# A change to a kernel

A Trainium2 kernel in raw Bass. Each change is traced through the code before it is run; then its result is given, and at the end why.

## The inputs

From the reference program:

~~~python
kernel_name = 'mk_flamingo_gated_d2_seqx_r8_b63ef2'
~~~

The reference program's inputs, by name, type and shape:

~~~text
x: float32 [8, 256, 256]
ctx_2048: float32 [8, 64, 256]
g_xattn: float32 [2]
g_ffn: float32 [2]
L0_xattn_Wq: float32 [256, 256]
L0_xattn_Wg: float32 [256, 256]
L0_xattn_bg: float32 [256]
L0_xattn_Wkv: float32 [512, 256]
L0_xattn_Wo: float32 [256, 256]
L0_ffn_router_w: float32 [8, 256]
L0_ffn_w_gate: float32 [8, 256, 176]
L0_ffn_w_up: float32 [8, 256, 176]
L0_ffn_w_down: float32 [8, 176, 256]
L0_ffn_sw_gate: float32 [256, 704]
L0_ffn_sw_up: float32 [256, 704]
L0_ffn_sw_down: float32 [704, 256]
L0_ffn_shared_gate_w: float32 [256]
L1_xattn_Wq: float32 [256, 256]
L1_xattn_bq: float32 [256]
L1_xattn_Wkv: float32 [256, 512]
L1_xattn_bkv: float32 [512]
L1_xattn_Wp: float32 [256, 256]
L1_xattn_bp: float32 [256]
L1_ffn_router_w: float32 [16, 256]
L1_ffn_gate_w: float32 [16, 176, 256]
L1_ffn_up_w: float32 [16, 176, 256]
L1_ffn_down_w: float32 [16, 256, 176]
L1_ffn_shared_gate_w: float32 [704, 256]
L1_ffn_shared_up_w: float32 [704, 256]
L1_ffn_shared_down_w: float32 [256, 704]
L1_ffn_se_gate_w: float32 [1, 256]
~~~

## The kernel

This version passes the check below. Parts that the changes do not touch are left out, as marked.

~~~python
import math
from contextlib import ExitStack
import concourse.bass as bass
from concourse import mybir
F32 = mybir.dt.float32
F16 = mybir.dt.float16
I16 = mybir.dt.int16
I32 = mybir.dt.int32
U32 = mybir.dt.uint32
ACT = mybir.ActivationFunctionType
ALU = mybir.AluOpType
AX = mybir.AxisListType.X
P = 128
D = 256
C = D // P
# ... lines 16 to 23 left out
class Count:
    def __init__(self, sem, start):
        self.sem, self.start = sem, start
def gated_flamingo(nc, a, out):
    T = a["x"].shape[0]
    NT = T // P
# ... lines 30 to 34 left out
    EG = a["gu0"].shape[2]
    EI = EG // 2
# ... lines 37 to 42 left out
    E = (a["gu0"].shape[0], a["gu1"].shape[0])
    TOPK = (2, 4)
    NG = tuple(((T * TOPK[l] + E[l] * (P - 1)) // P + 1) // 2 for l in range(2))
    NS = tuple(2 * n for n in NG)
    PK = tuple(D + E[l] for l in range(2))
    HW = 16.0
    xw = [nc.dram_tensor(f"token_table_{l}", [T + P, PK[l]], F32, kind="Internal").ap() for l in range(2)]
    ys = [nc.dram_tensor(f"slot_table_{l}", [NS[l] * P, D], F32, kind="Internal").ap() for l in range(2)]
    with ExitStack() as ctx:
        def sb(name, shape, dt=F32):
            return ctx.enter_context(nc.sbuf_tensor("sb_" + name, shape, dt))
        def sem(name):
            return ctx.enter_context(nc.semaphore(name))
        PS = ctx.enter_context(nc.psum_tensor("PS", [P, 8, 512], F32))
        x_sb = sb("x_sb", [P, NT, D])
# ... lines 58 to 69 left out
        wqp = sb("wqp", [P, 2, C, 2 * D], F16)
        wkv = sb("wkv", [P, 2, C, 2 * D], F16)
        rw = [sb(f"rw{l}", [P, 2, C, E[l] + 1], F16) for l in range(2)]
        ctxT = sb("ctxT_hl", [P, 2, C, CTX], F16)
        EXP_COLS = 16 * (2 * C * EG + 2 * 2 * D)
        region = sb("region", [P, EXP_COLS], F16)
        reg32 = region[:, :].bitcast(F32)
        half = EXP_COLS // 2
        GU = (region[:, half:half + 8 * 4 * EG // 1].rearrange("p (e h c n) -> p e h c n", e=8, h=2, c=C),
              region[:, 0:16 * 4 * EG].rearrange("p (e h c n) -> p e h c n", e=16, h=2, c=C))
        DN = (region[:, half + 8 * 4 * EG:EXP_COLS].rearrange("p (e h c n) -> p e h c n", e=8, h=2, c=2),
              region[:, 16 * 4 * EG:EXP_COLS].rearrange("p (e h c n) -> p e h c n", e=16, h=2, c=2))
        sgu = sb("sgu", [P, 2, C, SG], F16)
        sdn = sb("sdn", [P, 2, SFULL + 1, D], F16)
        stg = sb("stg", [P, 4, 2 * EG])
# ... lines 85 to 110 left out
        low32 = reg32[:, 6144:half // 2].rearrange("p (r n) -> p r n", n=512)
# ... lines 112 to 115 left out
        bg = reg32[0:LO_ROW + 1, 5700:5700 + D]
        bg_hi = reg32[0:LO_ROW + 1, 5956:5956 + D // 2].bitcast(F16)
# ... lines 118 to 126 left out
        place = sb("place", [P, 4, NT], U32)
        idf32 = w0_as_f32[:, 2400:2400 + max(NS)]
        bst2 = sb("bst2", [P, 2, 2, 16])
        tga = sb("tga", [P, 2])
# ... lines 131 to 164 left out
        def at_least(eng, s, base, n):
            if isinstance(base, int) and base + n <= 0:
                return
            assert isinstance(base, int) or n > 0, "a wait on a register's value has to be positive"
            if isinstance(s, Count):
                s, n = s.sem, n + s.start
            if isinstance(base, int):
                if base + n > 0:
                    eng.wait_ge(s, base + n)
            else:
                eng.wait_ge(s, base + n)
# ... lines 176 to 178 left out
        brow32 = xnf[0:LO_ROW + 1, 0:3, :]
        brow_hi = xnf[0:LO_ROW + 1, 4:6, :].rearrange("p t d -> p (t d)").bitcast(F16)[:, 0:3 * D].rearrange("p (n d) -> p n d", d=D)
        w0f, w1f, ctxf = reg32[:, 0:2560], reg32[:, 2560:4608], reg32[:, 4608:5632]
        w0v = w0f.rearrange("p (c n) -> p c n", c=C)
        W0_PARTS = (slice(2 * D, 4 * D), slice(0, 2 * D), slice(4 * D, 5 * D))
        w1v = w1f.rearrange("p (c n) -> p c n", c=C)
        rwf = [reg32[:, 5632:5632 + C * 9], reg32[:, 5664:5664 + C * 17]]
        def inside(base, s, lo, hi):
            return not isinstance(base, int) or lo <= base + s < hi
        def bc(ap, n):
            return ap.unsqueeze(len(ap.shape)).broadcast_to(list(ap.shape) + [n])
        kv_ps = sem("kv_ps"); kv_parts = sem("kv_parts"); kv_k = sem("kv_k"); kv_kh = sem("kv_kh")
        kv_kl = sem("kv_kl"); sum_ps = sem("sum_ps"); sum_f = sem("sum_f"); sum_hi = sem("sum_hi")
        nm_ready = sem("nm_ready"); rows_ready = sem("rows_ready")
        a_xn = sem("a_xn"); a_xT = sem("a_xT"); a_xh = sem("a_xh"); a_xl = sem("a_xl"); a_qg = sem("a_qg")
        a_act = sem("a_act"); a_phi = sem("a_phi"); a_phih = sem("a_phih"); a_phil = sem("a_phil")
        a_nd = sem("a_nd"); a_og = sem("a_og"); a_ogT = sem("a_ogT"); a_ogh = sem("a_ogh")
        a_ogl = sem("a_ogl"); a_out = sem("a_out"); a_x = sem("a_x")
        la_e, la_r, la_phi, la_att, la_og = (low32[:, i] for i in range(5))
        la_t = (low32[:, 5], low32[:, 6])
        la_z = sm[:, 0:2, :]
        la_x = [(wkh[:, 2 * u], wkh[:, 2 * u + 1]) for u in range(2)]
        la_ph, la_pl, la_oh, la_ol = (wkh[:, 4 + i] for i in range(4))
        def stats(*tiles):
            nc.vector.drain()
            for n, t in enumerate(tiles):
                nc.vector.bn_stats(bst[:, n, :], x_sb[:, t, :])
            nc.vector.drain()
            for n, t in enumerate(tiles):
                nc.vector.bn_aggr(mv[:, t, :], bst[:, n, :])
        def stats_end(first, end):
# ... lines 210 to 216 stand in the diff
                for n, (i, j) in enumerate(HL):
                    last = nc.tensor.matmul(out_, lhs(i, c), rhs(j, c), start=(c == 0 and n == 0 and not begun),
                                            stop=(c == C - 1 and n == 2 and not more))
            return last
        def bias_rows(out_, rows, skip=False):
            return nc.tensor.matmul(out_, ones_h[:, :], rows, start=False, stop=True, skip_group_check=skip)
        KSH = SFULL + 1
        BLK = T // 512
        NSH = BLK * KSH
        HALF = KSH
        HR = 4
        def both(name, *first):
            s = sem(name)
            return Count(s, 0), Count(s, first[0])
        r_xn = both("r_xn", NT // 2)
        r_xT = both("r_xT", NT // 2)
        r_xh = both("r_xh", NT // 2)
        r_xl = both("r_xl", NT // 2)
        r_lg = both("r_lg", NT // 2)
        r_lgc = both("r_lgc", NT // 2)
        r_xd = both("r_xd", NT // 2)
        r_nm = both("r_nm", 1)
        r_shift = both("r_shift", 1)
        r_exp = both("r_exp", 1)
        r_sel = both("r_sel", 1)
        r_wd = both("r_wd", 1)
        r_count = both("r_count", 1)
        r_past = both("r_past", 1)
        r_texp = both("r_texp", 1)
        r_slots = both("r_slots", 1)
        r_rows = both("r_rows", TOPK[0])
        r_list = both("r_list", 1)
        r_numbers = both("r_numbers", 1)
        r_ids = both("r_ids", 1)
        r_place = both("r_place", 1)
        r_tiles = both("r_tiles", 1)
        stored = both("stored", 16 * (NT // 2))
        wstored = both("wstored", 32)
        s_gu = both("s_gu", NSH)
        s_silu = both("s_silu", NSH)
        s_h = both("s_h", NSH)
        s_hh = both("s_hh", NSH)
        s_hl = both("s_hl", NSH)
        s_d = both("s_d", NSH)
        s_accr = both("s_accr", BLK)
        e_xT = both("e_xT", NG[0])
        e_xh = both("e_xh", NG[0])
        e_xl = both("e_xl", NG[0])
        e_gu = both("e_gu", NG[0])
        e_silu = both("e_silu", NG[0])
        e_h = both("e_h", NG[0])
        e_hT = both("e_hT", NG[0])
        e_hh = both("e_hh", NG[0])
        e_hl = both("e_hl", NG[0])
        e_d = both("e_d", NG[0])
        e_y = both("e_y", NG[0])
        XR = 4
# ... lines 274 to 282 stand in the diff
        onehot_r = xnf_flat.bitcast(F16).rearrange("p (k r t) -> p k r t", k=4, t=NT)
        onehot_c = [w0_as_f32.bitcast(F16)[:, 0:TOPK[l] * NT * NS[l]].rearrange("p (k j t) -> p k j t", k=TOPK[l], t=NT)
                    for l in range(2)]
        numbers = [w.rearrange("p (r t) -> p r t", t=NT) for w in
# ... lines 287 to 299 stand in the diff
        wtmp = [bst2[:, u, :, :] for u in range(2)]
        def token_rows(ap, t, n, cols):
            r = t * P + (P if t >= NT // 2 else 0)
            return ap[r:r + n * P, cols].rearrange("(n p) d -> p n d", p=P)
        CHOICES = 1
        LIST_STEP = tuple(CHOICES + k + 4 for k in TOPK)
        FIRST_STEPS = tuple(max(HALF + 2, n + 1) for n in LIST_STEP)
        def route_pe(pe, l):
            n = E[l] + 1
            for j in range(NT // 2 + 1):
                if j < NT // 2:
                    at_least(pe, r_xn[l], 0, j + 1)
                    at_least(pe, r_xd[l], 0, j + 1)
                    at_least(pe, r_xl[l], 0, j - 1)
                    for c in range(C):
                        for i in range(2):
                            last = nc.tensor.transpose(PS[:, j % 2, c * TB + i * P:c * TB + (i + 1) * P],
                                                       xnf[:, 2 * j + i, c * P:(c + 1) * P], idf[:, :])
                    last.then_inc(r_xT[l].sem, 1)
                if j >= 1:
                    at_least(pe, r_xl[l], 0, j)
                    at_least(pe, r_lgc[l], 0, j - 2)
                    for i in range(2):
                        t = 2 * (j - 1) + i
                        last = mm3(PS[:, 2 + (j - 1) % 2, i * n:(i + 1) * n], lambda i, c: xnT[:, i, c, t * P:(t + 1) * P],
                                   lambda j, c: rw[l][:, j, c, :])
                    last.then_inc(r_lg[l].sem, 1)
        def counts_pe(pe, l):
            at_least(pe, r_sel[l], 0, 1)
            cnt = PS[:, 6, 0:(NT + 1) * E[l]]
            nc.tensor.matmul(cnt, tri[:, :], selm[:, :, 0:E[l]], start=True, stop=False, skip_group_check=True)
            for t in range(NT):
                last = nc.tensor.matmul(PS[:, 6, (t + 1) * E[l]:(NT + 1) * E[l]], ones_h[:, :],
                                        selm[:, t:t + 1, 0:E[l]].broadcast_to([P, NT - t, E[l]]),
                                        start=False, stop=(t == NT - 1), skip_group_check=True)
            last.then_inc(r_count[l].sem, 1)
        def list_pe(pe, l, k):
# ... lines 337 to 340 left out
            if k == TOPK[l] - 1:
# ... lines 342 to 346 left out
        def route_act(act, l):
            act.wait_ge(rstd_ready, 2 + 3 * l)
            at_least(act, r_nm[l], 0, 1)
            for j in range(NT // 2 + 1):
                if j < NT // 2:
                    t = 2 * j
                    nc.scalar.activation(xnf[:, t, :], x_sb[:, t, :], ACT.Identity, bias=nmr[:, t:t + 1],
# ... lines 354 to 358 left out
        def softmax_act(act, l):
            at_least(act, r_shift[l], 0, 1)
            nc.scalar.activation(ex[:, :, 0:E[l]], ex[:, :, 0:E[l]], ACT.Exp)
            nc.scalar.activation(sm[:, 1, :], lg[:, :, E[l]], ACT.Exp, scale=-1.0).then_inc(r_exp[l].sem, 1)
        def route_dve(dve, l):
            n = E[l]
# ... lines 365 to 367 left out
            def normalise(t):
                nc.vector.tensor_scalar(xnf[:, t, :], x_sb[:, t, :], mv[:, t, 0:1], rstd[:, t:t + 1],
# ... lines 370 to 383 left out
        def best_dve(dve, l):
            n, k_ = E[l], TOPK[l]
# ... lines 386 to 403 left out
        def best_slots(dve, l):
            n, k_ = E[l], TOPK[l]
# ... lines 406 to 412 left out
        def weights_dve(dve, l):
            n = E[l]
# ... lines 415 to 433 left out
        def bases_dve(dve, l):
            n = E[l]
# ... lines 436 to 461 left out
        def slots_dve(dve, l):
            k_ = TOPK[l]
# ... lines 464 to 467 left out
            nc.vector.tensor_copy(place[:, 0:k_, :], s_).then_inc(r_place[l].sem, 1)
# ... lines 469 to 488 left out
        def list_dve(dve, l):
            k_, n = TOPK[l], NS[l]
# ... lines 491 to 497 left out
            nc.vector.tensor_tensor(expert_of[l], bc(texpf[:, 0:n], E[l]),
                                    io[:, 0:E[l]].unsqueeze(1).broadcast_to([P, n, E[l]]), ALU.is_equal)
            if l == 1:
                stores_needed(dve)
        def stores_needed(dve):
            for u in range(2):
                nc.vector.tensor_scalar(past_f[:, u, :], sm[0:1, 5, E[1] - TOPK[1]:E[1]], 0.25, -0.625 - 0.5 * u, ALU.mult, ALU.add)
# ... lines 505 to 508 left out
        def route_part_dve(dve, l, s):
            k_ = TOPK[l]
# ... lines 511 to 523 left out
                list_dve(dve, l)
        def route_part_pe(pe, l, s):
            k_ = TOPK[l]
            if s == CHOICES + 1:
                counts_pe(pe, l)
            elif s == CHOICES + 3:
                tiles_pe(pe, l)
            elif CHOICES + 4 <= s < CHOICES + 4 + k_:
                list_pe(pe, l, s - CHOICES - 4)
        def table_dma(sp, l):
            for j in range(NT // 2):
                at_least(sp, r_xn[l], 0, j + 1)
                at_least(sp, r_xd[l], 0, j + 1)
                sp.dma_start(token_rows(xw[l], 2 * j, 2, slice(0, D)), xnf[:, 2 * j:2 * j + 2, :]).then_inc(stored[l].sem, 16)
            at_least(sp, r_wd[l], 0, 1)
            for i in range(2):
                t = i * NT // 2
                sp.dma_start(token_rows(xw[l], t, NT // 2, slice(D, PK[l])), ex[:, t:t + NT // 2, 0:E[l]])\
                    .then_inc(wstored[l].sem, 16)
        def zero_fill(sp, l):
            sp.dma_start(xw[l][T // 2:T // 2 + P, :], zero[:, 0:PK[l]]).then_inc(zeroed[l], 16)
        ZERO_PARTS = 16
        def zero_slots(sp, n):
            tiles = NS[1] // ZERO_PARTS
            sp.dma_start(ys[1][n * tiles * P:(n + 1) * tiles * P, :].rearrange("(n p) d -> n p d", p=P),
                         xw[1][T // 2:T // 2 + P, 0:D].unsqueeze(0).broadcast_to([tiles, P, D])).then_inc(table_zeroed, 16)
        def rows_dma(sp, l):
            for g in range(NG[l]):
                at_least(sp, e_y[l], 0, g + 1)
                sp.dma_start(ys[l][2 * g * P:(2 * g + 2) * P, :].rearrange("(n p) d -> p n d", p=P),
                             yb[g % 2].rearrange("p (n d) -> p n d", n=2)).then_inc(e_st[l][g % 2].sem, 16)
                if l == 0 and g % 3 == 1 and g // 3 < LOOP_ITEMS:
# ... lines 556 to 562 stand in the diff
            def gather(g):
                at_least(pl, e_h[l], 0, g + 1 - XR)
                for n in range(2):
                    nc.gpsimd.indirect_dma_start(xg[l][:, 2 * (g % XR) + n, :], None, xw[l][:, :],
                                                 bass.IndirectOffsetOnAxis(ap=ids[:, 2 * g + n:2 * g + n + 1], axis=0))\
                        .then_inc(e_ld[l][g % XR].sem, 16)
            if l == 0:
                split_items(pl, 0, FIRST_ITEMS)
            at_least(pl, r_ids[l], 0, 1)
            at_least(pl, stored[l], 0, 16 * (NT // 2))
            at_least(pl, wstored[l], 0, 32)
            pl.wait_ge(zeroed[l], 16)
            for g in range(NG[l]):
                gather(g)
                n = g - 2
                if l == 0 and n >= 0 and n // 3 < LOOP_ITEMS:
                    split_part(pl, FIRST_ITEMS + n // 3, n % 3)
        def needed_rows(pl, end):
            at_least(pl, r_place[1], 0, 1)
            pl.wait_ge(past_ready, 1)
            past = [nc.gpsimd.value_load(past_i[0:1, u, end:end + 1], min_val=0, max_val=8 * NG[1] - 16) for u in range(2)]
            for u in range(2):
                at_least(pl, e_st[1][u], past[u], 16)
                nc.gpsimd.tensor_tensor(past_seen[:, u, end:end + 1], mhalf[0:1, 0:1], mhalf[0:1, 0:1], ALU.add)
        def stored_rows(pl, l):
            at_least(pl, r_place[l], 0, 1)
            for u in range(2):
                at_least(pl, e_st[l][u], 0, 16 * len(range(u, NG[l], 2)))
        def gather_rows(pl, t):
            r = t % CR
            at_least(pl, c_used[0], 0, t + 1 - CR)
            for k in range(TOPK[0]):
# ... lines 595 to 640 stand in the diff
            return 2 if l == 1 else 1
        LOW_AT = P // 2
        DOWN_PARTS = ((P, 0, 0, 0), (P, 0, 0, 1), (P, 1, 0, 0), (LOW_AT + EREM, 0, 1, 0), (LOW_AT + EREM, 0, 1, 1))
        def ffn_pe(pe, l):
            def shared_gate_up(s):
                u, k, b = s % 2, s % KSH, s // KSH
                at_least(pe, s_h[l], 0, s - 1)
                for h in range(2 if k < SFULL else 1):
                    last = mm3(PS[:, 2 * u + h, :], lambda i, c: sgu[:, i, c, (2 * k + h) * P:(2 * k + h + 1) * P],
                               lambda j, c: xnT[:, j, c, b * 512:(b + 1) * 512])
                last.then_inc(s_gu[l].sem, 1)
            def shared_down(s):
                k, v = s % KSH, s % HR
                at_least(pe, s_hl[l], 0, s + 1)
                if k == 0:
                    at_least(pe, s_accr[l], 0, s // KSH + 1 - sums_ahead(l))
                first = shared_sums(l, s)
                for i in range(4):
                    for n, (h, j) in enumerate(HL if k < SFULL else HL[:2]):
                        last = nc.tensor.matmul(PS[:, first + i // 2, i % 2 * D:(i % 2 + 1) * D],
                                                wkh[:, HR * h + v, i * P:(i + 1) * P],
                                                sdn[:, j, k, :], start=(k == 0 and n == 0 and i % 2 == 0),
                                                stop=(k == KSH - 1 and n == 1), skip_group_check=True)
                last.then_inc(s_d[l].sem, 1)
            at_least(pe, r_lgc[l], 0, NT // 2)
            pe.wait_ge(shared_ready[l], 1)
            for s in range(FIRST_STEPS[l]):
                route_part_pe(pe, l, s)
                if s < HALF:
                    shared_gate_up(s)
                if 2 <= s < HALF + 2:
                    shared_down(s - 2)
# ... lines 673 to 677 left out
            def transposes(base, s):
                at_least(pe, e_ld[l][s % XR], base * 8, 32 * (s // XR + 1))
                for n in range(2):
                    for c in range(C):
                        last = nc.tensor.transpose(PS[:, 4 + s % 2, (2 * n + c) * P:(2 * n + c + 1) * P],
                                                   xg[l][:, 2 * (s % XR) + n, c * P:(c + 1) * P], idf[:, :])
                last.then_inc(e_xT[l].sem, 1)
            def experts(base, s):
                j = slice(2 * (base + s), 2 * (base + s) + 2) if isinstance(base, int) else bass.ds(base * 2 + 2 * s, 2)
                return nc.values_load_multi_w_load_instructions(
                    texp[0:1, j], [mybir.EngineType.PE], min_val=0, max_val=E[l] - 1,
                    skip_runtime_bounds_check_because="the table's entries are clamped to E - 1 where it is written")[1]
            def group(base, s):
                u = s % 2
                if inside(base, s, 0, NG[l] - 1):
                    transposes(base, s + 1)
                if inside(base, s, 0, NG[l]):
                    e = experts(base, s)
                    at_least(pe, e_xl[l], base, s + 1)
                    for n in range(2):
                        last = mm3(PS[:, 2 * u + n, 0:EG], lambda i, c: wkh[:, 2 * u + i, (2 * n + c) * P:(2 * n + c + 1) * P],
                                   lambda h, c: GU[l][:, bass.ds(e[n], 1), h, c, :].rearrange("p o n -> p (o n)"))
                    last.then_inc(e_gu[l].sem, 1)
                at_least(pe, e_hl[l], base, s - 1)
                if inside(base, s, 1, NG[l] + 1):
# ... lines 703 to 708 left out
                if inside(base, s, 2, NG[l] + 2):
                    e = experts(base, s - 2)
                    at_least(pe, e_y[l], base, s - 2)
                    for n in range(2):
                        for p, (r, i, c, h) in enumerate(DOWN_PARTS):
                            last = nc.tensor.matmul(PS[:, 7, n * D:(n + 1) * D],
                                                    wkh[0:r, 4 + 2 * u + i, (2 * c + n) * P:(2 * c + n + 1) * P],
                                                    DN[l][0:r, bass.ds(e[n], 1), h, c, :].rearrange("p o n -> p (o n)"),
# ... lines 717 to 719 left out
            steps(pe, NG[l] + 2, XR, XR, 3, group)
            pe.drain().then_inc(experts_used, 1)
            at_least(pe, e_h[l], 0, NG[l])
            for s in range(HALF, NSH + 2):
                if s < NSH:
# ... lines 725 to 730 left out
        def ffn_act(act, l):
# ... lines 732 to 753 left out
            def group(base, s):
                u = s % 2
                if inside(base, s, 0, NG[l] - 1):
                    high_x(base, s + 1)
                if inside(base, s, 0, NG[l]):
                    at_least(act, e_gu[l], base, s + 1)
                    at_least(act, e_h[l], base, s - 1)
                    nc.scalar.activation(wk1[:, u, 0:EG].rearrange("p (n i) -> p n i", n=2), PS[:, 2 * u:2 * u + 2, 0:EI],
                                         ACT.Silu, scale=1 / SW).then_inc(e_silu[l].sem, 1)
                if inside(base, s, 1, NG[l] + 1):
                    at_least(act, e_hT[l], base, s)
                    nc.scalar.activation(wkh[:, 6 - 2 * u, 0:2 * P], PS[:, 6, 0:2 * P], ACT.Copy)
                    nc.scalar.activation(wkh[0:EREM, 6 - 2 * u, 2 * P:4 * P], PS[0:EREM, 6, 2 * P:4 * P],
                                         ACT.Copy).then_inc(e_hh[l].sem, 1)
            at_least(act, s_d[l], 0, HALF)
            high_x(0, 0)
            steps(act, NG[l] + 1, 2, 4, 2, group)
            at_least(act, e_d[l], 0, NG[l])
            for s in range(HALF, NSH + 1):
                if s < NSH:
                    shared_silu(s)
                if s >= HALF + 1:
                    shared_high(s - 1)
                if l == 0:
                    ahead_act(act, s - HALF)
        def ffn_dve(dve, l):
            n_ = E[l]
            def shared_out(b):
                at_least(dve, s_d[l], 0, (b + 1) * KSH)
                dve.drain()
                first = shared_sums(l, b * KSH)
                for i in range(4):
                    t = 4 * b + i
                    last = nc.vector.scalar_tensor_tensor(x_sb[:, t, :], PS[:, first + i // 2, i % 2 * D:(i % 2 + 1) * D],
                                                          sgate[:, t:t + 1], x_sb[:, t, :], ALU.mult, ALU.add)
                last.then_inc(s_accr[l].sem, 1)
            def combine(t):
                r = t % CR
                at_least(dve, c_ld[r], 0, 16 * TOPK[0] * (t // CR + 1))
                for k in range(2):
                    dve.drain()
# ... lines 795 to 820 stand in the diff
                dve.drain()
                at_least(dve, s_silu[l], 0, s + 1)
                at_least(dve, s_hh[l], 0, s - 1)
                up = PS[0:r, 2 * u + 1, :] if k < SFULL else PS[SREM:2 * SREM, 2 * u, :]
                nc.vector.scalar_tensor_tensor(wk1[0:r, 2 + u, :], up, 1 / SW, wk1[0:r, u, :],
                                               ALU.mult, ALU.mult).then_inc(s_h[l].sem, 1)
            def shared_low(s):
                u, r = s % 2, (P if s % KSH < SFULL else SREM)
                at_least(dve, s_hh[l], 0, s + 1)
                at_least(dve, s_d[l], 0, s + 1 - HR)
                low = wkh[:, HR + s % HR, :] if r == P else wkh[SREM:2 * SREM, s % HR, :]
                nc.vector.tensor_tensor(low, wk1[0:r, 2 + u, :], wkh[0:r, s % HR, :],
                                        ALU.subtract).then_inc(s_hl[l].sem, 1)
            for s in range(max(HALF + 3, FIRST_STEPS[l])):
                if s == HALF + 2:
                    shared_out(0)
                route_part_dve(dve, l, s)
                if s < HALF:
                    shared_product(s)
                if 1 <= s < HALF + 1:
                    shared_low(s - 1)
            def low_x(base, s):
                at_least(dve, e_xh[l], base, s + 1)
                nc.vector.tensor_tensor(wkh[:, 2 * (s % 2) + 1, :], PS[:, 4 + s % 2, :], wkh[:, 2 * (s % 2), :],
                                        ALU.subtract).then_inc(e_xl[l].sem, 1)
                j = slice(2 * (base + s), 2 * (base + s) + 2) if isinstance(base, int) else bass.ds(base * 2 + 2 * s, 2)
                v, r = s % 2, 2 * (s % XR)
                nc.vector.tensor_tensor(wtmp[v][:, :, 0:n_], xg[l][:, r:r + 2, D:D + n_], expert_of[l][:, j, :], ALU.mult)
                dve.drain()
                nc.vector.tensor_reduce(wv[v], wtmp[v][:, :, 0:n_], AX, ALU.add)
                dve.drain()
            def group(base, s):
                u = s % 2
                if inside(base, s, 0, NG[l] - 1):
                    low_x(base, s + 1)
                if inside(base, s, 0, NG[l]):
                    at_least(dve, e_silu[l], base, s + 1)
                    for n in range(2):
                        last = nc.vector.scalar_tensor_tensor(wk1[:, 2 + u, n * EI:(n + 1) * EI], PS[:, 2 * u + n, EI:EG],
                                                              wv[u][:, n:n + 1], wk1[:, u, n * EI:(n + 1) * EI],
                                                              ALU.mult, ALU.mult)
                    last.then_inc(e_h[l].sem, 1)
                if inside(base, s, 1, NG[l] + 1):
                    at_least(dve, e_hh[l], base, s)
                    nc.vector.tensor_tensor(wkh[:, 7 - 2 * u, 0:2 * P], PS[:, 6, 0:2 * P], wkh[:, 6 - 2 * u, 0:2 * P],
                                            ALU.subtract)
                    nc.vector.tensor_tensor(wkh[LOW_AT:LOW_AT + EREM, 6 - 2 * u, 2 * P:4 * P], PS[0:EREM, 6, 2 * P:4 * P],
                                            wkh[0:EREM, 6 - 2 * u, 2 * P:4 * P], ALU.subtract).then_inc(e_hl[l].sem, 1)
                if inside(base, s, 2, NG[l] + 2):
                    at_least(dve, e_d[l], base, s - 1)
                    at_least(dve, e_st[l][u], base * 8, 16 * ((s - 2) // 2))
                    nc.vector.tensor_copy(yb[u], PS[:, 7, :]).then_inc(e_y[l].sem, 1)
            nc.vector.memset(wkh[LOW_AT - 32:LOW_AT, 4::2, 2 * P:4 * P], 0.0)
            dve.drain()
            low_x(0, 0)
            steps(dve, NG[l] + 2, XR, XR, 3, group)
            for s in range(HALF, NSH + 3):
                i = s - HALF
                if i >= KSH + 2 and (s - 2) % KSH == 0:
                    shared_out((s - 2) // KSH - 1)
                if s < NSH:
                    shared_product(s)
                if l == 0:
                    ahead_dve(dve, i)
                if HALF + 1 <= s < NSH + 1:
# ... lines 886 to 898 stand in the diff
                    if b == 0:
                        stats_end(0, EARLY)
            return combine
        p_v = sem("p_v"); p_vq = sem("p_vq"); p_vT = sem("p_vT"); p_sv = sem("p_sv"); p_wh = sem("p_wh")
        p_k = sem("p_k"); p_kq = sem("p_kq"); p_kT = sem("p_kT"); p_kd = sem("p_kd"); p_kpad = sem("p_kpad"); p_kf = sem("p_kf"); p_ks = sem("p_ks")
        q_xn = sem("q_xn"); q_xT = sem("q_xT"); q_xh = sem("q_xh"); q_xl = sem("q_xl"); q_ps = sem("q_ps")
        q_frac = sem("q_frac"); q_int = sem("q_int"); q_T = sem("q_T"); q_ready = sem("q_ready")
        h_qk = sem("h_qk"); h_max = sem("h_max"); h_exp = sem("h_exp")
        h_pT = [sem(f"h_pT{u}") for u in range(4)]; h_pv = sem("h_pv")
        o_norm = sem("o_norm"); o_T = sem("o_T"); o_hi = sem("o_hi"); o_lo = sem("o_lo"); o_y = sem("o_y"); o_x = sem("o_x")
        PAIRS = HEADS // 2
        NQ = NT * PAIRS
        AHEAD, BEHIND, LB = 2, 4, 5
        STEPS = NQ + 2 * PAIRS
        def wait_transposed(eng, n):
            if n >= 0:
                eng.wait_ge(h_pT[n % 4], 16 * (n // 4 + 1))
        GROUPS = NT // 2
        GSTEPS = 2 * PAIRS
        q_row = q_t = xn32[:, 0:2 * D]
        q_hl = xn32[:, 4 * D:6 * D].bitcast(F16).rearrange("p (h n) -> p h n", h=2)
        small = slotv
        q_ic = xn32[:, 8 * D:16 * D].bitcast(F16).rearrange("p (t n) -> p t n", t=2)[:, :, 0:4 * D]
        q_i = q_ic.rearrange("p t (h i d) -> p t h i d", i=4, d=HD)
        o_n = [xn32[:, u * D:(u + 2) * D] for u in (2, 14)]
        o_hl = xn32[:, 6 * D:8 * D].bitcast(F16).rearrange("p (h n) -> p h n", h=2)
        q_s = small[:, 2:4, :]
        o_sum = [small[:, 6 + u] for u in range(2)]
        h_nb = [small[:, 10 + u, 0:2] for u in range(3)]
        h_any = [wk1[:, u // 2, u % 2 * (CTX // 2):(u % 2 + 1) * (CTX // 2)].bitcast(F16) for u in range(6)]
        q_iT = [w.bitcast(F16).rearrange("p (g n) -> p g n", n=P) for w in
# ... lines 930 to 952 left out
        def values_act_weights(act):
            act.wait_ge(p_sv, 1)
            for c in range(C):
                last = nc.scalar.activation(wqp[:, 0, c, D:2 * D], w1v[:, c, 3 * D:4 * D], ACT.Copy,
# ... lines 957 to 984 left out
        def values_dve_weights(dve):
            dve.wait_ge(p_wh, 1)
            for c in range(C):
                nc.vector.scalar_tensor_tensor(wqp[:, 1, c, D:2 * D], w1v[:, c, 3 * D:4 * D], svw[:, c:c + 1],
                                               wqp[:, 0, c, D:2 * D], ALU.mult, ALU.subtract)
        def keys_pe_products(pe, j):
            if j > 0:
                pe.wait_ge(p_kf, j)
            for t in (2 * j, 2 * j + 1):
                bank = PS[:, 7, t % 2 * D:(t % 2 + 1) * D]
                for c in range(C):
                    for n, (i, h) in enumerate(HL):
# ... lines 997 to 1031 left out
        def keys_apart(dve):
            at_least(dve, p_kd, 0, KT)
            for u in range(2):
                at_least(dve, e_st[0][u], 0, 16 * len(range(u, NG[0], 2)))
# ... lines 1036 to 1042 left out
        def deviations_dve(dve, n, first, end):
            dve.wait_ge(rstd_ready, n)
            nc.vector.scalar_tensor_tensor(nmr[:, first:end], mv[:, first:end, 0], -1.0, rstd[:, first:end],
# ... lines 1046 to 1055 left out
        def query_products(pe, G, j):
            at_least(pe, q_xl, 0, G + 1)
            out_ = q_bank[:, j * D:(j + 1) * D]
            mm3(out_, lambda i, c: q_hl[:, i, (2 * j + c) * P:(2 * j + c + 1) * P],
                lambda i, c: wqp[:, i, c, 0:D], more=True)
# ... lines 1061 to 1098 left out
        def ahead_pe(pe, i):
            if i == 8:
                at_least(pe, e_y[0], 0, NG[0])
# ... lines 1102 to 1133 left out
        def attn1_pe(pe):
# ... lines 1135 to 1162 left out
            def project(o, j):
                at_least(pe, o_lo, 0, o + 1)
                out_ = o_bank[:, j * D:(j + 1) * D]
                mm3(out_, lambda i, c: o_hl[:, i, (2 * j + c) * P:(2 * j + c + 1) * P],
                    lambda i, c: wqp[:, i, c, D:2 * D], more=True)
# ... lines 1168 to 1170 left out
            at_least(pe, s_h[0], 0, NSH)
# ... lines 1172 to 1200 left out
        def attn1_act(act):
            def exponentials(s):
                u, pair, v = s % 3, s % PAIRS, (s // PAIRS) % 2
                wait_transposed(act, s - 4)
                if s == 2:
                    at_least(act, c_used[0], 0, NT)
# ... lines 1207 to 1215 left out
            at_least(act, s_hl[0], 0, NSH)
            at_least(act, s_d[0], 0, NSH)
# ... lines 1218 to 1234 left out
        def attn1_dve(dve, combine):
# ... lines 1236 to 1254 left out
            def update(o):
                at_least(dve, o_y, 0, o + 1)
                xt = x_sb[:, 2 * o:2 * o + 2, :].rearrange("p t d -> p (t d)")
                nc.vector.scalar_tensor_tensor(xt, o_bank, tgw[:, 1:2], xt, ALU.mult, ALU.add).then_inc(o_x, 1)
# ... lines 1259 to 1295 left out
        items = []
        gu1 = [(P, a["gu1"][e].rearrange("(c p) n -> p c n", c=C), GU[1][:, e, 0], GU[1][:, e, 1]) for e in range(E[1])]
        GU_EARLY = half // (4 * EG)
        items += gu1[:GU_EARLY]
        items += [(P, a["dn1"][e].rearrange("(c p) n -> p c n", c=2), DN[1][:, e, 0], DN[1][:, e, 1]) for e in range(E[1])]
        items += gu1[GU_EARLY:]
        EXPERTS_END = len(items)
        g = a["sgu1"].rearrange("(c p) n -> p c n", c=C)
        for n in range(4):
            cols = slice((n % 2) * (SG // 2), (n % 2 + 1) * (SG // 2))
            items.append((P, g[:, n // 2:n // 2 + 1, cols], sgu[:, 0, n // 2:n // 2 + 1, cols], sgu[:, 1, n // 2:n // 2 + 1, cols]))
        g = a["sdn1"][0:SFULL * P, :].rearrange("(c p) n -> p c n", p=P)
        for n in range(0, SFULL, 2):
            cs = slice(n, min(n + 2, SFULL))
            items.append((P, g[:, cs, :], sdn[:, 0, cs, :], sdn[:, 1, cs, :]))
        items.append((P, a["sdn1"][SFULL * P:, :].unsqueeze(1), sdn[:, 0, SFULL:SFULL + 1, :], sdn[:, 1, SFULL:SFULL + 1, :]))
        ROUNDS0 = 2 + E[0] // 2
# ... lines 1313 to 1315 left out
        def staged(n):
            rows, src = items[n][:2]
            _, c_, w_ = src.shape
            return stg[0:rows, n % 4, 0:c_ * w_].rearrange("p (c n) -> p c n", n=w_)
        def load_item(eng, n):
            eng.wait_ge(stg_split[n % 4], ROUNDS0 + n // 4)
            eng.dma_start(staged(n), items[n][1]).then_inc(stg_loaded[n % 4], 16)
        def wait_loaded(eng, n):
            eng.wait_ge(stg_loaded[n % 4], 16 * (ROUNDS0 + n // 4 + 1))
        def split_part(pl, n, part):
            rows, src, hi, lo = items[n]
# ... lines 1327 to 1336 left out
            else:
# ... lines 1338 to 1341 left out
                if n == len(items) - 1:
                    pl.drain().then_inc(shared_ready[1], 1)
        def split_turn(s):
            free = [r for r in range(NQ) if all(query_step(r, j) is None for j in (ROWS, *range(PARTS, PARTS + 4)))]
            turns = 3 * (len(items) - BEFORE_KEYS)
# ... lines 1347 to 1351 left out
        def split_items(pl, first, end):
            for n in range(first, end):
                for part in range(3):
                    split_part(pl, n, part)
        def attn1_sp(sp):
            for s in range(NQ):
                at_least(sp, h_exp, 0, 2 * s + 2)
                at_least(sp, h_pv, 0, s - 3)
                if s == 2:
                    at_least(sp, c_used[0], 0, NT)
                sp.dma_start_transpose(h_T[s % 4].rearrange("p (g n) -> p g n", n=P), h_p[s % 4]).then_inc(h_pT[s % 4], 16)
                n, part = split_turn(s - 1)
                if part == 2 and n + 4 < len(items):
                    load_item(sp, n + 4)
        @block.sync
        def _(sp):
# ... lines 1368 to 1371 left out
            sp.dma_start(x_sb[:, :, :], a["x"].rearrange("(t p) d -> p t d", p=P)).then_inc(ld_x, 16)
            sp.dma_start(g4[:, 0:2], a["g_xattn"].rearrange("(o n) -> o n", o=1).broadcast_to([P, 2])).then_inc(ld_small, 16)
            sp.dma_start(g4[:, 2:4], a["g_ffn"].rearrange("(o n) -> o n", o=1).broadcast_to([P, 2])).then_inc(ld_small, 16)
            for n, name in enumerate(("bq", "bk", "bp")):
# ... lines 1376 to 1386 left out
            def load(slot, rounds, src, cols, rows=P):
                at_least(sp, stg_split[slot], *rounds)
                sp.dma_start(stg[0:rows, slot, 0:cols].rearrange("p (c n) -> p c n", n=src.shape[-1]), src)\
# ... lines 1390 to 1398 left out
            def two_experts(base, s):
                for k in range(2):
                    e = base * 2 + 2 * s + k if isinstance(base, int) else bass.ds(base * 2 + (2 * s + k), 1)
                    ge = a["gu0"][e] if isinstance(base, int) else a["gu0"][e, :, :].rearrange("o h n -> (o h) n")
                    de = a["dn0"][e] if isinstance(base, int) else a["dn0"][e, :, :].rearrange("o h n -> (o h) n")
                    load(2 * k, (base, 2 + s), ge.rearrange("(c p) n -> p c n", c=C), 2 * EG)
                    load(2 * k + 1, (base, 2 + s), de.rearrange("(c p) n -> p c n", c=2), 2 * D)
            sp.wait_ge(zeroed[1], 16)
            for s in range(E[0] // 2):
# ... lines 1408 to 1424 left out
        def split_on_pool(pl, slot, seen, cols, hi, lo, rows=P):
            pl.wait_ge(stg_loaded[slot], seen)
            w = stg[0:rows, slot, 0:cols]
# ... lines 1428 to 1432 left out
        def split_layer0(pl):
# ... lines 1434 to 1445 left out
            split_experts0(pl, KEYS_EXPERT[2], E[0] - 2)
        def split_experts0(pl, first, end):
            for e in range(first, end):
                k, seen = e % 2, 16 * (3 + e // 2)
                split_on_pool(pl, 2 * k, seen, 2 * EG, GU[0][:, e, 0].rearrange("p c n -> p (c n)"),
# ... lines 1451 to 1453 left out
            if end == E[0]:
# ... lines 1455 to 1480 left out
        def queries(pl, G):
# ... lines 1482 to 1484 left out
            for t in (2 * G, 2 * G + 1):
                last = nc.gpsimd.tensor_scalar(q_row[:, t % 2 * D:(t % 2 + 1) * D], x_sb[:, t, :], rstd[:, t:t + 1], nmr[:, t:t + 1],
# ... lines 1487 to 1547 left out
        def _(pl):
# ... lines 1549 to 1596 left out
            def inverse_deviation(n, first=0, end=NT):
                pl.wait_ge(stats_ready, n + 1)
                nc.gpsimd.tensor_tensor(rstd[:, first:end], ve[:, first:end], mhalf[:, first:end],
# ... lines 1600 to 1603 left out
            split_experts0(pl, E[0] - 2, E[0])
# ... lines 1605 to 1611 left out
        def _(act):
# ... lines 1613 to 1617 left out
            def high_w1():
                act.wait_ge(ld_w1, 16)
                nc.scalar.activation(wqp[:, 0, :, 0:D], w1v[:, :, 0:D], ACT.Copy, scale=SW)
# ... lines 1621 to 1645 left out
            def normalise(base, s):
                at_least(act, a_xT, base, s - 1)
                for i in range(2):
                    if isinstance(base, int):
                        t = 2 * (base + s) + i
                        xt, r, m = x_sb[:, t, :], rstd[:, t:t + 1], nmr[:, t:t + 1]
                    else:
                        t = bass.ds(base * 2 + (2 * s + i), 1)
                        xt, r, m = x_sb[:, t, :].rearrange("p o d -> p (o d)"), rstd[:, t], nmr[:, t]
                    last = nc.scalar.activation(xnf[:, 2 * (s % 2) + i, :], xt, ACT.Identity, bias=m, scale=r)
# ... lines 1656 to 1698 left out
        def _(dve):
# ... lines 1700 to 1702 left out
            for n, cols in enumerate(W0_PARTS):
# ... lines 1704 to 1706 left out
            def low_w1():
                dve.wait_ge(hi_done, 5)
                nc.vector.scalar_tensor_tensor(wqp[:, 1, :, 0:D], w1v[:, :, 0:D], SW, wqp[:, 0, :, 0:D],
# ... lines 1710 to 1719 left out
                nc.vector.tensor_scalar(tga[:, :], tgw[:, 2:4], 1 / HW, None, ALU.mult)
# ... lines 1721 to 1763 left out
            def batch(s):
# ... lines 1765 to 1773 left out
                if s >= 4:
                    at_least(dve, a_out, 0, s - 3)
                    t = 2 * (s - 4)
                    xt = x_sb[:, t:t + 2, :].rearrange("p t d -> p (t d)")
                    nc.vector.scalar_tensor_tensor(xt, PS[:, 6, :], tg[:, 0:1], xt, ALU.mult, ALU.add).then_inc(a_x, 1)
# ... lines 1779 to 1816 left out
        def _(pe):
# ... lines 1818 to 1824 left out
            for t in range(KT):
# ... lines 1826 to 1835 left out
                for b in (2 * t, 2 * t + 1):
                    r = slice(SB_ * (b % 2), SB_ * (b % 2 + 1))
                    for m in range(C):
# ... lines 1839 to 1841 left out
                        for n, (i, j) in enumerate(HL):
# ... lines 1843 to 1856 left out
            def summary(base, s, i, m, k):
                b = base + s if isinstance(base, int) else bass.ds(base + s, 1)
# ... lines 1859 to 1862 left out
            def batch(s):
# ... lines 1864 to 1877 left out
                if 1 <= s < NB + 1:
                    at_least(pe, a_phil, 0, s)
                    at_least(pe, a_og, 0, s - 1)
                    for k in range(2):
                        for i in range(2):
                            for m in range(C):
                                n_ = P // HD if k else P
                                o_ = PS[:, 3 + k, (i * C + m) * n_:(i * C + m + 1) * n_]
                                for n, (h, j) in enumerate(HL):
# ... lines 1887 to 1922 left out
def laid_out(inputs):
    import numpy as np
    v = {k: np.asarray(a) for k, a in inputs.items()}
# ... lines 1926 to 1940 left out
    for l, (g, u, d) in enumerate(((v["L0_ffn_sw_gate"], v["L0_ffn_sw_up"], v["L0_ffn_sw_down"]),
# ... lines 1942 to 1951 left out
def kernel(**inputs):
# ... lines 1953 to 1957 left out
    aps = {k: nc.dram_tensor(k, v.shape, _mybir.dt.from_np(v.dtype), kind="ExternalInput").ap()
           for k, v in arrays.items()}
# ... lines 1960 to 1964 left out
~~~

## The check

Each version is built for the chip and then run in the instruction-level simulator with its race detector on. The run must end, and the outputs must be finite and agree with the reference within bounds. A version can fail by a data race, a semaphore race, a deadlock, NaN or inf, wrong values, a read of memory that it has not written, or a refusal by the build. The simulator fills memory that was never written with NaN and refuses most reads of bytes that still belong to an earlier tile.

## Change 1, to the kernel above

~~~diff
--- before.py
+++ after.py
@@ -210,7 +210,7 @@
             nc.vector.drain()
             nc.vector.tensor_scalar(ve[:, first:end], mv[:, first:end, 1], LN_EPS, None, ALU.add).then_inc(stats_ready, 1)
         EARLY = LATE = 4
-        LOW_STEP, HIGH_STEP = 8, 16
+        PAIRS_LEAD, LAST_PAIRS = 2, 16
         STATS_STEPS = (4, 8, 14)
         def mm3(out_, lhs, rhs, more=False, begun=False):
             for c in range(C):
@@ -274,9 +274,10 @@
         CR = 4
         e_ld = list(zip(*(both(f"e_ld{u}", 32 * len(range(u, NG[0], XR))) for u in range(XR))))
         e_st = list(zip(*(both(f"e_st{u}", 16 * len(range(u, NG[0], 2))) for u in range(2))))
-        c_ld, sum_ld = (list(w) for w in zip(*(both(f"c_ld{r}", 16 * TOPK[0] * NT // CR) for r in range(CR))))
-        sum_ld += [Count(sem(f"sum_ld{r}"), 0) for r in range(CR, NT // 2)]
-        high_ld = [Count(s.sem, s.start + 32 * len(range(u, NG[1], XR))) for u, s in enumerate(e_ld[1])]
+        c_ld, pair_ld = (list(w) for w in zip(*(both(f"c_ld{r}", 16 * TOPK[0] * NT // CR) for r in range(CR))))
+        pair_ld += [Count(s.sem, s.start + 32 * len(range(u, NG[1], XR))) for u, s in enumerate(e_ld[1])]
+        pair_ld += [Count(sem(f"pair_ld{m}"), 0) for m in range(2 * CR, 4 * CR)]
+        PAIR_SEMS = len(pair_ld)
         c_used = both("c_used", NT)
         xnf_flat = xnf[:, :, :].rearrange("p t d -> p (t d)")
         xg = [xnf_flat[:, 0:2 * XR * PK[l]].rearrange("p (r d) -> p r d", d=PK[l]) for l in range(2)]
@@ -287,13 +288,10 @@
                    (region[:, half - 5120:half - 5120 + P * NT], ctxT[:, :, :, :].rearrange("p h c n -> p (h c n)"))]
         yb = [w0_as_f32[:, 512 * u:512 * (u + 1)] for u in range(2)]
         expert_of = [w0_as_f32[:, 1024:1024 + NS[l] * E[l]].rearrange("p (j e) -> p j e", e=E[l]) for l in range(2)]
-        stg_flat = stg[:, :, :].rearrange("p s n -> p (s n)")
-        wqp32 = wqp[:, :, :, :].rearrange("p h c n -> p (h c n)").bitcast(F32)
         yr = [xnf_flat[:, r * 2 * D:(r + 1) * 2 * D].rearrange("p (k d) -> p k d", d=D) for r in range(CR)]
-        y_sum = [w[:, n * D:(n + 1) * D] for w, tiles in ((stg_flat, 8), (wqp32, 4), (xnf_flat[:, 12 * D:16 * D], 4))
-                 for n in range(tiles)]
-        y_high = [reg32[:, t * D:(t + 1) * D] for t in range(NT)]
-        y_last = [reg32[:, (NT + t) * D:(NT + t + 1) * D] for t in range(NT)]
+        GU_PLACES = E[1] * 4 * EG // 2 // D
+        choice_at = {3: 0, 2: NT, 1: GU_PLACES, 0: GU_PLACES + NT}
+        y_rows = {k: reg32[:, first * D:(first + NT) * D].rearrange("p (t d) -> p t d", d=D) for k, first in choice_at.items()}
         past_ready = sem("past_ready")
         table_zeroed = sem("table_zeroed")
         wv = [sm[:, 12 + u, 0:2] for u in range(2)]
@@ -556,7 +554,7 @@
                     load_item(sp, FIRST_ITEMS + 4 + g // 3)
         def out_dma(sp):
             for t in range(NT):
-                at_least(sp, c_used[1], 0, t + 1)
+                at_least(sp, c_used[1], 0, t // 2 + 1)
                 at_least(sp, s_accr[1], 0, t // 4 + 1)
                 sp.dma_start(out.rearrange("(t p) d -> t p d", p=P)[t], x_sb[:, t, :]).then_inc(out_done, 16)
         def ffn_pool(pl, l):
@@ -595,46 +593,18 @@
                 nc.gpsimd.indirect_dma_start(yr[r][:, k, :], None, ys[0][:, :],
                                              bass.IndirectOffsetOnAxis(ap=place[:, k, t:t + 1], axis=0))\
                     .then_inc(c_ld[r].sem, 16)
-        def gather_tile(pl, place_, k, t, done, add=False):
-            nc.gpsimd.indirect_dma_start(place_[t], None, ys[1][:, :],
-                                         bass.IndirectOffsetOnAxis(ap=place[:, k, t:t + 1], axis=0),
-                                         compute_op=ALU.add if add else ALU.bypass).then_inc(done.sem, 16)
-        ROWS_AHEAD = 6
-        OWN_LAST = range(NT - ROWS_AHEAD, NT)
-        def write_low(pl, t):
-            gather_tile(pl, y_sum, 3, t, sum_ld[t // 2])
-        def add_low(pl, t):
-            if t % 2 == 0:
-                at_least(pl, sum_ld[t // 2], 0, 32)
-            gather_tile(pl, y_sum, 2, t, sum_ld[t // 2], add=True)
-        def write_high(pl, t):
-            gather_tile(pl, y_high, 1, t, high_ld[t // 4])
-        def add_high(pl, t):
-            if t % 4 == 0:
-                at_least(pl, high_ld[t // 4], 0, 64)
-            gather_tile(pl, y_high, 0, t, high_ld[t // 4], add=True)
-        def write_last(pl, t):
-            if t % 2 == 0:
-                at_least(pl, sum_ld[t // 2], 0, 64)
-            gather_tile(pl, y_last, 0, t, sum_ld[t // 2])
+        def pair_of(k, t):
+            return (TOPK[1] - 1 - k) * NT // 2 + t // 2
         def combine_rows(pl):
-            needed_rows(pl, 0)
-            for t in range(ROWS_AHEAD):
-                write_low(pl, t)
-            needed_rows(pl, 1)
-            for t in range(ROWS_AHEAD, NT):
-                add_low(pl, t - ROWS_AHEAD)
-                write_low(pl, t)
-            needed_rows(pl, 2)
-            for t in range(ROWS_AHEAD):
-                add_low(pl, NT - ROWS_AHEAD + t)
-                write_high(pl, t)
-            needed_rows(pl, 3)
-            for t in range(ROWS_AHEAD, NT):
-                add_high(pl, t - ROWS_AHEAD)
-                write_high(pl, t)
-            for t in OWN_LAST:
-                write_last(pl, t)
+            for k in range(TOPK[1] - 1, -1, -1):
+                needed_rows(pl, TOPK[1] - 1 - k)
+                for t in range(NT):
+                    m = pair_of(k, t)
+                    if t % 2 == 0:
+                        at_least(pl, pair_ld[m % PAIR_SEMS], 0, 32 * (m // PAIR_SEMS))
+                    nc.gpsimd.indirect_dma_start(y_rows[k][:, t, :], None, ys[1][:, :],
+                                                 bass.IndirectOffsetOnAxis(ap=place[:, k, t:t + 1], axis=0))\
+                        .then_inc(pair_ld[m % PAIR_SEMS].sem, 16)
         def shared_sums(l, s):
             return 6 if l == 1 and s // KSH % 2 else 4
         def sums_ahead(l):
@@ -795,26 +765,19 @@
                     last = nc.vector.scalar_tensor_tensor(x_sb[:, t, :], yr[r][:, k, :], tga[:, 0:1],
                                                           x_sb[:, t, :], ALU.mult, ALU.add)
                 last.then_inc(c_used[0].sem, 1)
-            def add_rows(t, y):
-                return nc.vector.scalar_tensor_tensor(x_sb[:, t, :], y[t], tga[:, 1:2], x_sb[:, t, :], ALU.mult, ALU.add)
-            def combine_low(*tiles):
+            def combine_pair(m):
+                k, t = TOPK[1] - 1 - m // (NT // 2), 2 * (m % (NT // 2))
+                at_least(dve, pair_ld[m % PAIR_SEMS], 0, 32 * (m // PAIR_SEMS + 1))
+                xt = x_sb[:, t:t + 2, :]
+                last = nc.vector.scalar_tensor_tensor(xt, y_rows[k][:, t:t + 2, :], tga[:, 1:2], xt, ALU.mult, ALU.add)
+                if k == 0:
+                    last.then_inc(c_used[1].sem, 1)
+            def combine_pairs(i):
+                def through(i):
+                    return TOPK[1] * NT // 2 if i >= LAST_PAIRS else max(0, PAIRS_LEAD + 3 * i // 2)
                 dve.drain()
-                for t in tiles:
-                    at_least(dve, sum_ld[t // 2], 0, 64)
-                    add_rows(t, y_sum)
-            def combine_high(*tiles):
-                dve.drain()
-                for t in tiles:
-                    of_four = range(t // 4 * 4, t // 4 * 4 + 4)
-                    at_least(dve, high_ld[t // 4], 0, 16 * (4 + sum(1 for i in of_four if i not in OWN_LAST)))
-                    last = add_rows(t, y_high)
-                    if t not in OWN_LAST:
-                        last.then_inc(c_used[1].sem, 1)
-            def combine_last(*tiles):
-                dve.drain()
-                for t in tiles:
-                    at_least(dve, sum_ld[t // 2], 0, 96)
-                    add_rows(t, y_last).then_inc(c_used[1].sem, 1)
+                for m in range(through(i - 1), through(i)):
+                    combine_pair(m)
             def shared_product(s):
                 u, k = s % 2, s % KSH
                 r = P if k < SFULL else SREM
@@ -886,13 +849,8 @@
                     shared_low(s - 1)
                 if l == 0 and 1 <= i < 1 + NT - LATE:
                     combine(i - 1)
-                if l == 1 and 0 <= i - LOW_STEP < NT // 2:
-                    combine_low(2 * (i - LOW_STEP), 2 * (i - LOW_STEP) + 1)
-                if l == 1 and i >= HIGH_STEP and s < NSH + 2:
-                    combine_high(2 * (i - HIGH_STEP), 2 * (i - HIGH_STEP) + 1)
-                if l == 1 and s == NSH + 2:
-                    combine_high(*range(2 * (i - HIGH_STEP), NT))
-                    combine_last(*OWN_LAST)
+                if l == 1 and i <= LAST_PAIRS:
+                    combine_pairs(i)
                 if l == 0 and i in STATS_STEPS:
                     b = STATS_STEPS.index(i)
                     stats(*range(4 * b, 4 * b + 4))
~~~

### Trace

1. The diff in order:
   - `LOW_STEP, HIGH_STEP` become `PAIRS_LEAD, LAST_PAIRS = 2, 16`.
   - `sum_ld` and `high_ld` become one list, `pair_ld`: second counts of `c_ld`, then counts on `e_ld`'s semaphores after layer 1's, then new semaphores.
   - `y_sum`, `y_high` and `y_last` (in `stg`, `wqp`, `xnf` and the low part of `reg32`) become `y_rows`, all in `reg32`, placed by `choice_at`.
   - `out_dma` waits for `t // 2 + 1` on `c_used[1]`.
   - `combine_rows` becomes four passes of plain gathers without accumulate.
   - DVE's three combine functions become `combine_pair` and `combine_pairs`, called while `i <= LAST_PAIRS`.

2. Sizes. The old `y_sum` had 8 + 4 + 4 = 16 tiles indexed by `t`, and the statistics cover 3·4 + 4 tiles, so NT = 16 and T = 2048. `GU` and `DN` give E = (8, 16). Then NG[0] = 20; NG[1] = ((8192 + 16·127)//128 + 1)//2 = (79 + 1)//2 = 40, and NS[1] = 80. EG is `gu0`'s last dimension, and `gu0`'s layout is on a left-out line. The old eight 256-column tiles in `stg` need 8·EG ≥ 2048, so EG ≥ 256.

3. Is the semaphore list long enough, and do reused entries mix? It has 4 + 4 + 8 = 16 entries for 4·8 = 32 pairs. Pair 0 waits for start + 0, its two gathers add 32, and pair 16 on the same entry waits for start + 32 before issuing. DVE waits 32 for m = 0 and 64 for m = 16. Two gathers per count, both required, so a full count means both landed. The Trainium skill's DMA page says only the full 16 means all data landed, and each threshold here is a whole sum. The counts close.

4. Can a pair's increments on an `e_ld` semaphore meet PE's `at_least(pe, e_ld[l][s % XR], ...)` of a late group? Entry 4 starts after 32·10 of layer 1. The last expert gathers are issued before the combine gathers on the Pool queue. `gather(39)` waits for `e_h` ≥ 36, which follows PE's transposes of group 36, but the waits for groups 37 to 39 can still be open when pair 5 is issued after the first `needed_rows`. The old `high_ld` shared the same semaphores after the third `needed_rows`, which covers only expert 14's end, so its margin was similar in kind. A possible weakness, made earlier by this change; it remains open and ranks as possible.

5. DVE order. `through(-1)` = max(0, 2 − 2) = 0, `through(0)` = 2, `through(1)` = 3, `through(8)` = 14, `through(15)` = 24, `through(16)` = 32. Every m occurs once. Within one step, consecutive m name different tiles (24 to 31 is k = 0, t = 0, 2, ..., 14). The same tile's next update is in a later step, after `dve.drain()`; `shared_out` drains too. The read-modify-write of `x_sb` is ordered.

6. Output. Only k = 0 increments `c_used[1]`, once per pair, eight in all. For t = 15, `out_dma` waits for 8; for t = 0 it waits for 1, the pair holding tiles 0 and 1. `s_accr[1]` covers the shared part. Operands of `combine_pair` are SBUF [P, 2, 256] on both sides and a [P, 1] scalar, legal on VectorE. Closed. No deadlock appears either: the Pool gathers wait on stores and on earlier gathers, never on DVE's combine.

7. The new destinations. Layer 1's `GU` takes `region[:, 0:16*4*EG]`, 32·EG fp32 columns, and `DN` the 16·512 = 8192 columns after it. `GU_PLACES` = 64·EG//2//256 = EG//8. Choice 3 takes places 0 to 15 and choice 2 places 16 to 31, both in `GU`. Choice 1 takes `GU_PLACES` + 0..15 and choice 0 `GU_PLACES` + 16..31. One `DN` expert is 2·2·256 fp16 = 512 fp32 columns, two places. So choice 1 lies over DN experts 0 to 7, and choice 0 over DN experts 8 to 15; tiles 14 and 15 of choice 0 lie on expert 15 (shifted down by a fraction of a place if EG is not a multiple of 8).

8. Are the weights dead when each pass begins? `needed_rows(pl, end)` waits for stores counted from `sm[0:1, 5, E[1] - TOPK[1]:E[1]]`, scaled by 0.25 − 0.625 − 0.5u. For 5 tiles and u = 0 that is 0.625, rounded to 1, plus the one store added in the wait: groups 0 and 2, which covers tile 4. So the quantity is the tile at which experts 12, 13, 14 and 15 end. Choice 3 and choice 2 begin after experts 12 and 13; 8192 columns over 2·EG ≥ 512 reach at most expert 15 in the extreme EG = 256, and a lower one for a larger EG. Choice 1, on DN 0 to 7, begins after expert 14. A store of a group follows its matmuls through `e_d` and `e_y`, so DN 0 to 7 are finished.

9. Choice 0 begins after the end of expert 15's real rows. Does anything still read DN expert 15 then? PE runs `steps(pe, NG[l] + 2, ...)`, always 40 groups. The table `texp` is "clamped to E - 1 where it is written", so tiles past the last real one name expert 15. Real tiles are the sum of ceil(count/128) over 16 experts: 8192 choices make 64 tiles plus about half a tile per expert, about 72, or 36 groups. 79 tiles, the most possible, would need nearly every expert only a few rows over a multiple of 128. Groups 36 to 39 therefore run as padding and read `DN[l][0:r, bass.ds(e[n], 1), h, c, :]` with e = 15.

10. Is there an order between those reads and the gathers of choice 0? The last `needed_rows` waits for `e_st` only through group 35. A store of group 35 shows that PE has already read group 35's `DN` weights; the down products of groups 36 to 39 come later, gated by `e_hl` and `e_y`, none of which Pool waits on. The `pair_ld` waits on Pool order only earlier gathers. The max of `8 * NG[1] - 16` is only a bound. So the gathers of tiles 14 and 15, k = 0, write SBUF bytes that PE's down products of the padding groups read, with nothing between.

11. Did the old layout meet this? `y_high` used places 0 to 15 and `y_last` only places 26 to 31, all below `GU_PLACES` ≥ 32, so no DN byte was ever overwritten. The hazard is new. Its values would do no harm, since padding slots are not gathered by any token, so wrong outputs are not expected from it; the race remains.

12. Weighing. Counts, DVE order and output waits close. The shared `e_ld` semaphores are a possible semaphore race with an earlier counterpart. The write into DN expert 15 during padding groups is unordered on every schedule unless the routed tiles fill all 40 groups. The forecast is a data race in SBUF between the last choice's gathers and the padding groups' down products.

Verdict before the run: it fails with a data race (chance of passing: 27 in 100).

### Result

The version failed with a semaphore race.

~~~text
SemaphoreRace: Pool (I-2058) increments semaphore 199:e_ld1 from 480 to 496 and is not ordered after PE (I-13699)'s wait for it >= 480, which can be met by Pool (I-1980) (incremented it to 464), Pool (I-1983) (incremented it to 480) and also by Pool (I-1983) (incremented it to 480) and this update: on hardware the wait may pass after either.
~~~

## Trying a fix

Step 4 names this race: `e_ld1` ends layer 1 at 160 + 320 = 480, awaited by PE for group 37; pair 5's first gather, I-2058, adds 16. Step 3's "start + 0" wait never exists: `at_least` returns at `base + n <= 0` before adding `s.start`. Pool must wait for 480 first.

~~~diff
--- before.py
+++ after.py
@@ -602,5 +602,6 @@
                     m = pair_of(k, t)
                     if t % 2 == 0:
-                        at_least(pl, pair_ld[m % PAIR_SEMS], 0, 32 * (m // PAIR_SEMS))
+                        done = pair_ld[m % PAIR_SEMS]
+                        at_least(pl, done.sem, done.start, 32 * (m // PAIR_SEMS))
                     nc.gpsimd.indirect_dma_start(y_rows[k][:, t, :], None, ys[1][:, :],
                                                  bass.IndirectOffsetOnAxis(ap=place[:, k, t:t + 1], axis=0))\
~~~

With the start passed as the base, Pool waits for 480 before pair 5, so its increments follow those PE counted; the other inherited semaphores gain the same wait, and new ones with start 0 still skip it. Those gathers are already issued, so no deadlock appears. The race of steps 9 and 10, choice 0 over `DN` expert 15 during padding groups, is untouched and may now show, which weighs heavily. Chance of passing: 40 in 100.

The patched version failed with a data race.

~~~text
RaceCondition: Single-core race (core 0)
WRITE(sb_region) without proper synchronization with prior op READ(sb_region) which is PE instruction #5296, but this WRITE is only synchronized with PE instructions through #5218. The current op is SDMA packets on SWDGE queue 0 (qPoolDynamic) engines 0,1,2,3,4,5,6,7,8,9,10,11,12,13,14,15 (#214 on engine 0).
Prior Instruction I-14409 :  PE Matmult out=[dt.float32@PS_set+3840:[[4096, 128], [1, 256]]] in=[dt.float16@sb_region_set:R[PE_tmp_14399][[38912, 128], [1, 256]], dt.float16@sb_wkh_set+3712:[[4096, 128], [1, 128]]] start_tensor_calc=False stop_tensor_calc=False tile_size=(128, 128) tile_position=(0, 0) 
[cut]
~~~

### A second try, on top of the first

The first fault is gone and one it hid shows, the race of steps 9 and 10. The message, cut after the prior read, sets a Pool-queue gather against PE I-14409 (#5296), ordered only through #5218; `PS_set+3840` is bank 7, a down product. The row of 38912 gives EG = 352 and `GU_PLACES` = 44, so choice 0's tiles 14 and 15 take places 74 and 75, exactly `DN` expert 15. The last `needed_rows` likely covers only that expert's real tiles, while padding groups still read it, their entries being clamped to E - 1. The `choice_at` placement set this off. Before tile 14 Pool must wait for every group's store; `stored_rows(pl, 1)` supplies that. Tiles 0 to 13 lie on experts 8 to 14, already finished, so waiting earlier is unnecessary.

~~~diff
--- before.py
+++ after.py
@@ -601,4 +601,6 @@
                 for t in range(NT):
                     m = pair_of(k, t)
+                    if k == 0 and t == NT - 2:
+                        stored_rows(pl, 1)
                     if t % 2 == 0:
                         done = pair_ld[m % PAIR_SEMS]
~~~

Each store follows `e_y`, hence `e_d` and the group's down products, so waiting for 20 stores of each parity orders all 40 groups' reads of expert 15 before the last two gathers. SP issues those stores without needing the combine, so no deadlock is expected. The remaining risk is a further unordered overlap of the new places, or a left-out use of `reg32`; neither shows in the printed lines. Chance of passing: 82 in 100.

The patched version passed the check.

The run confirms both cures in the simulator; the patched version was not run on a chip. The wait before tiles 14 and 15 gives up their overlap with the padding groups. "Pool must wait for every group's store" is too strong: places 32 and 33, in `GU` and used by no choice, would hold that pair without it. The reach of the last `needed_rows` rests on left-out lines and is inferred. The `c_ld` waits in the first hunk were not tested alone.

## Why change 1 failed

The first message states its rule: an increment must be ordered after the wait that it could help satisfy, or, as the first patch arranges, after the increments which that wait counted. Before the change, `write_high` reached `e_ld1` only in the third pass, after `needed_rows(pl, 2)`. A stored group g proves PE passed the waits up to group g + 3, so group 37 needs group 34 stored; expert 12 likely ends near group 29. `gather(39)` proves only group 36, which fits `e_ld0` going unreported.

The second rule: bytes may be overwritten only after every read of them, those of padding groups included. The old places all lay below `GU_PLACES`, clear of `DN`.

A chip is exposed to the first fault too: the Trainium skill's DMA page reports a shared count being filled by a later DMA, with stale partitions, on trn2. If group 37 is padding, outputs may survive; that was not run.

The trace in hindsight. Step 4 reached the exact place, groups 37 to 39 waiting on `e_ld`, then left it open because the old margin was "similar in kind". The kind was the same, but the change made the margin much shorter. Old `write_high` for tiles 4 and 5 on `e_ld1` followed expert 14's end, and tile 6 onward followed `needed_rows(pl, 3)`; the new pair 5 follows only expert 12's end. Counting 13 experts at about 4.5 tiles, against the 69 tiles needed to reach group 34, would have shown it. The same count for 15 experts gives about 67.5, so the old order for tiles 4 and 5 seems to have rested on the drawn counts.

Step 3 is wrong where it says "Pair 0 waits for start + 0": for a sum of 0 `at_least` returns without a wait. It also closed the counts without PE as a third user.

Steps 9 and 10 hold: the second run reports their race. Step 12 ranked it first, though choice 3 is issued earlier, so the semaphore race stopped the first run.

Step 8 let choice 2 reach expert 15 at EG = 256, yet its pass waits only for expert 13. The row of 38912 in the second message gives EG = 352, at which choice 2 stays on `GU` experts 5 to 11, so that pass is clear.

To carry over. When a semaphore is reused for a new stream, find the last wait on its old count and show that the new stream's first increment is ordered after that wait or after the increments it counts. Recheck this when the reuse moves earlier in the kernel, and check that a wait helper really waits when its count is 0. When memory is reused, count the reads of padding work too.
